# A change to a kernel

A Trainium2 kernel in raw Bass. Each change is traced through the code before it is run; then its result is given, and at the end why.

## The inputs

From the reference program:

~~~python
kernel_name = 'mk_gnn_preln_d4_gnn_r8_098d6d'
~~~

The reference program's inputs, by name, type and shape:

~~~text
x: float32 [6250, 64]
src: int32 [200000]
dst: int32 [200000]
edge_attr_32: float32 [200000, 32]
edge_attr_64: float32 [200000, 64]
edge_weight: float32 [200000]
L0_gnn_u: float32 [16, 1]
L0_gnn_W1: float32 [97, 128]
L0_gnn_b1: float32 [128]
L0_gnn_W2: float32 [128, 64]
L0_gnn_b2: float32 [64]
L1_gnn_W: float32 [128, 64]
L1_gnn_b: float32 [64]
L2_gnn_eps: float32 [1]
L3_gnn_w_msg: float32 [2, 128, 192]
L3_gnn_b_msg: float32 [2, 128]
L3_gnn_w_ih: float32 [2, 192, 128]
L3_gnn_w_hh: float32 [2, 192, 64]
L3_gnn_b_ih: float32 [2, 192]
L3_gnn_b_hh: float32 [2, 192]
~~~

## The kernel

This version passes the check below. Parts that the changes do not touch are left out, as marked.

~~~python
from contextlib import ExitStack
import concourse.bass as bass
from concourse import mybir
from concourse.alu_op_type import AluOpType as ALU
F32 = mybir.dt.float32
BF16 = mybir.dt.bfloat16
FP16 = mybir.dt.float16
I32 = mybir.dt.int32
ACT = mybir.ActivationFunctionType
AX_X = mybir.AxisListType.X
PE, DVE, ACTE = mybir.EngineType.PE, mybir.EngineType.DVE, mybir.EngineType.Activation
SPE = mybir.EngineType.SP
P = 128
N = 6250
E = 200000
EP = 125
NT = E // EP
D = 64
DA = 32
HID = 128
HI = -(-N // P)
# ... lines 22 to 24 left out
WGRP = 4
SLAB_W = 40
# ... lines 27 to 29 left out
NPAD = NWIN * W
NB = NPAD // P
HGRP = 16
TPAD = NT + WGRP
RU = 16
RG = RU // 2
WT = NWIN * RU // NT
QUAD = 4
NG = NT // RG
ROW = DA + 3
TB = -(-NT // P)
TLAST = NT - (TB - 1) * P
KB = -(-NWIN // P)
GT = 16
SG = 2 * HI
ST = SG * GT
SBLK = -(-ST // P)
STAIL = ST - (SBLK - 1) * P
# ... lines 48 to 53 stand in the diff
class Scope(ExitStack):
    spent = []
    made = 0
    def __init__(self, nc, turn=""):
        super().__init__()
        self.nc, self.turn = nc, turn
    def sb(self, name, shape, dt):
        return self.enter_context(self.nc.sbuf_tensor(name + self.turn, shape, dt))
    def ps(self, name, shape, dt=F32):
        return self.enter_context(self.nc.psum_tensor(name + self.turn, shape, dt))
    def sem(self, name):
        Scope.made += 1
        handle = self.nc.alloc_semaphore(f"{name}_{Scope.made}")
        self.spent.append(handle)
        return handle
# ... lines 69 to 72 left out
        self.eng, self.sem, self.n = eng, sem, 0
# ... lines 74 to 84 left out
def prepare_keys(nc, g, src, dst, edge_weight):
    with Scope(nc) as s:
        raw_i = s.sb("raw_i", [EP, 2, NT], I32)
        raw_w = s.sb("raw_w", [EP, NT], F32)
        part_i = s.sb("part_i", [EP, NT], I32)
        tile_i = s.sb("tile_i", [P, 2, TB, EP], I32)
        tile_f = s.sb("tile_f", [P, 2, TB, EP], F32)
        key_i = s.sb("key_i", [EP, 4, NT], I32)
        count_i = s.sb("count_i", [P, NWIN], I32)
        turned = s.ps("turned", [P, 8, 512])
        loaded = s.sem("loaded")
        consts = s.sem("consts")
# ... lines 97 to 107 left out
        def _(act):
            for n, x in enumerate((src, dst)):
                rows = x.rearrange("(t e) -> t e", e=EP)
                full = (TB - 1) * P
                act.dma_start(tile_i[:, n, 0:TB - 1, :],
                              rows[0:full, :].rearrange("(b t) e -> t b e", t=P)).then_inc(loaded, 16)
                act.dma_start(tile_i[0:TLAST, n, TB - 1, :], rows[full:NT, :]).then_inc(loaded, 16)
        @block.gpsimd
        def _(pool):
            pool.iota(count_i[:, :], pattern=[[1, NWIN]], base=0, channel_multiplier=0).then_inc(consts, 1)
            pool.iota(g["rowid_i"][:, :], pattern=[[0, 1]], base=0, channel_multiplier=1).then_inc(consts, 1)
            pool.memset(g["ident"][:, :], 0.0).then_inc(consts, 1)
            pool.memset(g["below"][:, :], 1.0).then_inc(consts, 1)
            pool.memset(g["ones"][:, :], 1.0).then_inc(consts, 1)
            pool.wait_ge(consts, 5)
            pool.affine_select(out=g["ident"][:, :], in_=g["ident"][:, :], compare_op=ALU.not_equal, fill=1.0,
                               base=0, pattern=[[-1, P]], channel_multiplier=1).then_inc(consts, 1)
            pool.affine_select(out=g["below"][:, :], in_=g["below"][:, :], compare_op=ALU.is_gt, fill=0.0,
                               base=0, pattern=[[1, P]], channel_multiplier=-1).then_inc(consts, 1)
            pool.tensor_copy(g["iota"][:, :], count_i[:, 0:512]).then_inc(consts, 1)
            pool.tensor_copy(g["rowid"][:, :], g["rowid_i"][:, :]).then_inc(consts, 1)
            pool.memset(g["mkeys"][:, NT:TPAD], -1.0).then_inc(consts, 1)
            pool.memset(g["lo_tiles"][:, NT:TPAD], 0.0).then_inc(consts, 1)
        @block.tensor
        def _(pe):
            pe.wait_ge(tiles_float, 4)
            pe.wait_ge(consts, 11)
            for n in range(2):
                for b in range(TB):
                    rows = P if b < TB - 1 else TLAST
                    last = nc.tensor.transpose(turned[0:EP, 4 * n + b // 4, (b % 4) * P:(b % 4) * P + rows],
                                               tile_f[0:rows, n, b, :], g["ident"][0:rows, 0:rows])
                last.then_inc(turned_ready, 1)
        @block.vector
        def _(dve):
# ... lines 143 to 148 left out
            dve.wait_ge(consts, 11)
            nc.vector.memset(g["zerob"][:, :], 0.0).then_inc(dve_step, 1)
# ... lines 151 to 159 left out
            step(nc.vector.tensor_single_scalar(part_i[:, :], raw_i[:, 0, :], 7, ALU.arith_shift_right))
# ... lines 161 to 163 left out
            step(nc.vector.tensor_copy(g["iota_rg"][:, :, :], g["iota"][:, 0:P].unsqueeze(2).broadcast_to([P, P, RG])))
# ... lines 165 to 169 left out
            for n in range(2):
                dve.wait_ge(turned_ready, n + 1)
                flat = turned[0:EP, 4 * n:4 * n + 4, :].rearrange("p a b -> p (a b)")
                if n:
                    step(nc.vector.tensor_copy(g["dkey"][:, 0:NT], flat[:, 0:NT]))
                step(nc.vector.tensor_copy(key_i[:, n, :], flat[:, 0:NT]))
            s_i, d_i, u_i, v_i = (key_i[:, n, :] for n in range(4))
            step(nc.vector.tensor_single_scalar(u_i, d_i, 3, ALU.arith_shift_right))
            step(nc.vector.tensor_single_scalar(v_i, d_i, W - 1, ALU.bitwise_and))
            step(nc.vector.tensor_single_scalar(d_i, s_i, 7, ALU.arith_shift_right))
            step(nc.vector.scalar_tensor_tensor(raw_w[:, :], d_i, float(W), v_i, ALU.mult, ALU.add))
# ... lines 181 to 183 left out
def one_hots(nc, g, out_lo, out_hi, n):
    def keys(x, width):
        return x[:, bass.ds(n * RG, RG)].unsqueeze(1).broadcast_to([EP, width, RG])
    nc.vector.tensor_tensor(out_lo, g["iota_rg"][0:EP, :, :], keys(g["lo"], P), ALU.is_equal)
    return nc.vector.tensor_tensor(out_hi, g["iota_rg"][0:EP, 0:HI, :], keys(g["hi"], HI), ALU.is_equal)
def count_sources(nc, g):
    with Scope(nc) as s:
# ... lines 191 to 195 left out
        hist = s.ps("hist", [P, HI])
        sums = s.ps("sums", [P, 2, HI])
# ... lines 198 to 203 left out
        def _(dve):
            step = Serial(dve, dve_step)
            step(nc.vector.memset(zeros[:, :], 0.0))
            with dve.Fori(0, NG // 2) as i:
# ... lines 208 to 212 left out
            step(nc.vector.memset(g["out_deg"][:, HI:NB], 0.0))
# ... lines 214 to 216 left out
            step(nc.vector.tensor_tensor(upto[:, :], upto[:, :], totals[:, :], ALU.subtract))
            step(nc.vector.tensor_tensor(g["start"][:, 0:HI], sums[:, 0, :], upto[:, :], ALU.add))
        @block.tensor
        def _(pe):
            pe.sem_inc(oh_used, 2)
            nc.tensor.matmul(hist[:, :], g["zerob"][:, 0:P], g["zerob"][:, 0:HI], start=True, stop=True)
            with pe.Fori(0, NG // 2) as i:
                for h in range(2):
                    pe.wait_ge(oh_ready, 2 * i + h + 1)
                    for u in range(RG):
                        last = nc.tensor.matmul(hist[:, :], oh_lo[:, h, :, u], oh_hi[:, h, :, u], start=False,
                                                stop=True, skip_group_check=True)
# ... lines 229 to 233 left out
def rank_and_build(nc, g, edge_attr_32, sorted_rows, slabs):
    with Scope(nc) as s:
# ... lines 236 to 243 left out
        place_i = s.sb("place_i", [EP, 2, RG], I32)
        attr = s.sb("attr", [EP, 2, RG, DA], F32)
        rows = s.sb("rows", [EP, 2, RG, ROW], F32)
# ... lines 247 to 251 left out
        turned = s.ps("turned_lo", [P, 2, QUAD, P], BF16)
        part = [s.ps(f"part{b}", [P, HI, W]) for b in range(2)]
        same0 = s.ps("same0", [EP, QUAD * EP])
        same1 = s.ps("same1", [EP, QUAD * EP])
        count_rows = [s.ps(f"count_rows{b}", [EP, 2, HI]) for b in range(2)]
        running = s.ps("running", [P, HI])
# ... lines 258 to 272 left out
        pool_turns = s.sem("pool_turns")
        iota_ready = s.sem("iota_ready")
        keys_ready = s.sem("keys_ready")
        made = s.sem("made")
        used = s.sem("used")
# ... lines 278 to 282 left out
        MOST = NWIN * NT
        RING = 2 * SLAB_W // WT
        attr_in, scattered = (attr0, attr1), (scattered0, scattered1)
# ... lines 286 to 288 left out
        def _(sp):
            sp.sem_inc(slab_free, RING)
            with sp.Fori(0, NG // 2 // RING) as r:
                for k in range(2):
                    with sp.Fori(0, RING // 2) as m:
                        i = r * RING + k * (RING // 2) + m
                        for h in range(2):
                            sp.wait_ge(rows_ready, 2 * i + h + 1)
                            sp.dma_start(attr[:, h].rearrange("p j c -> p (j c)"),
                                         attrs[:, bass.ds((2 * i + h) * RG * DA, RG * DA)]).then_inc(attr_in[h], 16)
                    n = r * 2 + k
                    sp.wait_ge(copied, n * SLAB_W + SLAB_W + 2)
                    sp.dma_start(slabs[bass.ds(r, 1), :, :].rearrange("a p (h c) -> p (a h) c", c=SPAN)
# ... lines 302 to 304 left out
                    sp.sem_inc(slab_free, RING // 2)
        @block.gpsimd
        def _(pool):
            with pool.Fori(0, NG // 2) as i:
                for h in range(2):
                    pool.wait_ge(places_ready, 2 * i + h + 1)
                    pool.wait_ge(rows_ready, 2 * i + h + 3)
                    pool.sem_inc(pool_turns, 1)
                    for u in range(RG):
                        pool.indirect_dma_start(sorted_rows[:, :],
                                                bass.IndirectOffsetOnAxis(ap=place_i[:, h, u:u + 1], axis=0),
                                                rows[:, h, u, :], None).then_inc(scattered[h], 16)
# ... lines 317 to 319 left out
        def _(dve):
# ... lines 321 to 334 left out
            def window(i, j, before, offset):
                base = g["winbase"][0:EP, bass.ds(i * WT + j, 1)]
                with dve.Fori(before[j], before[j + 1]) as v:
                    t = nc.s_assert_within(v * WGRP - offset[j], 0, NT, skip_runtime_bounds_check_because=RANGES)
                    slot = v & 1
                    keys = window_keys[:, bass.ds(slot * WGRP, WGRP)]
                    dve.wait_ge(used, v + 1)
                    nc.vector.tensor_scalar(keys, g["mkeys"][:, bass.ds(t, WGRP)], base, KEY_SCALE,
                                            ALU.subtract, ALU.mult).then_inc(keys_ready, 1)
                    nc.vector.tensor_tensor(
                        low[:, bass.ds(slot * (P * WGRP), P * WGRP)].rearrange("p (a b) -> p a b", b=WGRP),
                        iota_g[0:EP, 0:P, :],
                        g["lo_tiles"][:, bass.ds(t, WGRP)].unsqueeze(1).broadcast_to([EP, P, WGRP]), ALU.is_equal)
                    dve.wait_ge(keys_ready, v + 1)
                    nc.vector.tensor_tensor(
                        high[:, bass.ds(slot * (WGRP * KEYW), WGRP * KEYW)].rearrange("p (a b) -> p a b", b=WGRP),
                        iota_g[0:EP, :, :], keys.unsqueeze(1).broadcast_to([EP, KEYW, WGRP]), ALU.is_equal
                    ).then_inc(made, 1)
            nc.vector.tensor_scalar(iota_g[:, :, :], g["iota"][:, 0:KEYW].unsqueeze(2).broadcast_to([P, KEYW, WGRP]),
                                    KEY_SCALE, None, ALU.mult).then_inc(iota_ready, 1)
            dve.wait_ge(iota_ready, 1)
            dve.sem_inc(placed, 4)
            lo_hi(0, 0)
            mask(0, 0)
            def turn(i, first):
                before, offset = load_ranges(nc, g["win_table"], DVE, i * WT, WT, MOST)
# ... lines 361 to 380 left out
        def _(act):
            act.sem_inc(rows_ready, 2)
            def lo_rows(n, h, q):
                act.wait_ge(turned_ready, n + 1)
                nc.scalar.copy(lo_rows_b[:, h, q], turned[:, q, :, 0:EP])
                nc.scalar.copy(lo_rows_f[:, h, q], turned[:, q, :, 0:EP]).then_inc(lo_rows_ready, 1)
            def window(k, j, before):
                act.wait_ge(used, before[j + 1] + 2)
                nc.scalar.copy(slab[:, :, bass.ds(k * (WT * W) + j * W, W)], part[j % 2][:, :, :]
                               ).then_inc(copied, 1)
            nc.scalar.copy(counts[:, 0, :], g["start"][:, 0:HI]).then_inc(counts_ready, 1)
            for q in range(2):
                lo_rows(0, 0, q)
            def turn(i, k, first):
                before, _ = load_ranges(nc, g["win_table"], ACTE, i * WT, WT, MOST)
                act.wait_ge(slab_free, i + 1)
                for h in range(2):
                    n = 2 * i + h
                    for u in range(RG):
                        act.wait_ge(updated, n * RG + u + 1)
                        nc.scalar.copy(counts[:, (u + 1) % 2, :], running[:, :]).then_inc(counts_ready, 1)
                        if u in (3, 5):
                            lo_rows(n + 1, 1 - h, u // 4)
                        if u == 7:
                            act.wait_ge(attr_in[h], 16 * (i + 1))
# ... lines 406 to 408 left out
                            nc.scalar.copy(rows[:, h, :, DA:ROW],
                                           g["sdw"][:, bass.ds(n * RG, RG), :]).then_inc(rows_ready, 1)
# ... lines 411 to 420 left out
        def _(pe):
            pe.sem_inc(count_rows_ready, 1)
# ... lines 423 to 436 left out
            def chain(n, h, u):
# ... lines 438 to 441 left out
                nc.tensor.matmul(running[:, :], oh_lo[:, h, :, u], oh_hi[:, h, :, u], start=False, stop=True,
                                 skip_group_check=True).then_inc(updated, 1)
# ... lines 444 to 449 left out
            def window(i, j, before):
                out = part[j % 2][:, :, :].rearrange("p a b -> p (a b)")
                pe.wait_ge(copied, i * WT + j + 1)
                nc.tensor.matmul(out, g["zerob"][0:EP, 0:P], g["zerob"][0:EP, 0:KEYW], start=True, stop=True)
                with pe.Fori(before[j], before[j + 1]) as v:
                    slot = v & 1
                    pe.wait_ge(made, v + 1)
# ... lines 457 to 460 left out
                    last.then_inc(used, 1)
            pe.sem_inc(used, 2)
            pe.sem_inc(copied, 2)
# ... lines 464 to 466 left out
            with pe.Fori(0, NG // 2) as i:
                before, _ = load_ranges(nc, g["win_table"], PE, i * WT, WT, MOST)
# ... lines 469 to 478 left out
def scan_sorted(nc, g, sorted_rows, scanned, carries):
    J = 160
    STEPS = NT // J
    with Scope(nc) as s:
        rows = [s.sb(f"scan_rows{b}", [EP, J, ROW], F32) for b in range(2)]
# ... lines 484 to 524 left out
        def _(dve):
# ... lines 526 to 562 left out
            nc.vector.sem_inc(shifted, 1)
# ... lines 564 to 604 left out
def gather_runs(nc, pool, g, scanned, carries, ends, carry_in, sem):
    for b in range(HI):
        pool.indirect_dma_start(ends[:, b, :], None, scanned[:, :],
                                bass.IndirectOffsetOnAxis(ap=g["end_i"][:, b:b + 1], axis=0)).then_inc(sem, 16)
        pool.indirect_dma_start(carry_in[:, b, :], None, carries[:, :],
                                bass.IndirectOffsetOnAxis(ap=g["end_part_i"][:, b:b + 1], axis=0)
                                ).then_inc(sem, 16)
def find_ranges(nc, g, scratch):
    Q = KB + 1
    ROWLEN = Q * P
    with Scope(nc) as s:
        least = s.sb("least", [P, NT], F32)
        greatest = s.sb("greatest", [P, NT], F32)
        count_i = s.sb("tile_count_i", [P, NT], I32)
# ... lines 619 to 628 left out
        steps_i = s.sb("range_steps_i", [1, ROWLEN], I32)
        cum = s.sb("range_cum", [1, ROWLEN], F32)
        zero = s.sb("range_zero", [1, ROWLEN], F32)
        spread = s.ps("spread", [P, 8, 512])
        consts = s.sem("consts")
# ... lines 634 to 641 left out
        def _(pool):
            pool.iota(count_i[:, :], pattern=[[1, NT]], base=0, channel_multiplier=0).then_inc(consts, 1)
            pool.memset(zero[:, :], 0.0).then_inc(consts, 1)
        @block.tensor
        def _(pe):
            for c in range(2):
                for b in range(TB):
                    rows = P if b < TB - 1 else TLAST
                    last = nc.tensor.matmul(spread[:, 4 * c + b // 4, (b % 4) * P:(b % 4) * P + rows],
                                            g["span"][0:rows, c, b:b + 1].broadcast_to([rows, P]),
                                            g["ident"][0:rows, 0:rows], start=True, stop=True)
# ... lines 653 to 658 left out
        def _(dve):
            step = Serial(dve, dve_step)
            for q in range(KB):
                step(nc.vector.tensor_scalar(first_t[:, q:q + 1], g["rowid"][:, :], float(W), float(W * P * q),
                                             ALU.mult, ALU.add))
            step(nc.vector.tensor_scalar(first_t[:, KB:Q], g["rowid"][:, :], float(P), None, ALU.mult))
            step(nc.vector.tensor_scalar(last_t[:, 0:KB], first_t[:, 0:KB], float(W - 1), None, ALU.add))
            step(nc.vector.tensor_scalar(last_t[:, KB:Q], first_t[:, KB:Q], float(P - 1), None, ALU.add))
            dve.wait_ge(consts, 2)
            step(nc.vector.tensor_scalar(up[:, :], count_i[:, :], 1.0, None, ALU.add))
            step(nc.vector.tensor_scalar(down[:, :], count_i[:, :], -1.0, float(NT), ALU.mult, ALU.add))
# ... lines 670 to 680 left out
            dve.sem_inc(ends_ready, 1)
# ... lines 682 to 687 left out
            step(nc.vector.tensor_scalar(steps[:, :], steps[:, :], -float(NT), 1.0, ALU.add, ALU.max))
            step(nc.vector.tensor_scalar(left, left, -1.0, float(NT), ALU.mult, ALU.add))
            step(nc.vector.tensor_scalar(left, left, float(NT - 1), None, ALU.min))
            win, blk = slice(0, NWIN), slice(KB * P, KB * P + NB)
            step(nc.vector.tensor_scalar(steps[:, win], steps[:, win], float(WGRP - 1), None, ALU.add))
            step(nc.vector.tensor_scalar(steps[:, blk], steps[:, blk], float(HGRP - 1), None, ALU.add))
            for part, shift in ((win, 2), (blk, 4)):
                step(nc.vector.tensor_copy(steps_i[:, part], steps[:, part]))
                step(nc.vector.tensor_single_scalar(steps_i[:, part], steps_i[:, part], shift,
                                                    ALU.arith_shift_right))
                step(nc.vector.tensor_copy(steps[:, part], steps_i[:, part]))
            step(nc.vector.tensor_scalar(cum[:, blk], steps[:, blk], -float(HGRP), float(NT), ALU.mult, ALU.add))
            step(nc.vector.tensor_tensor(left[:, blk], left[:, blk], cum[:, blk], ALU.min))
            for part, n, size, table in ((win, NWIN, WGRP, g["win_table"]), (blk, NB, HGRP, g["blk_table"])):
# ... lines 702 to 704 left out
                step(nc.vector.tensor_tensor(cum[:, part], cum[:, part], steps[:, part], ALU.subtract))
                step(nc.vector.scalar_tensor_tensor(table[:, 1:2 * n + 1:2], cum[:, part], float(size), left[:, part],
                                                    ALU.mult, ALU.subtract))
# ... lines 708 to 713 left out
def load_ranges(nc, table, engine, first, count, most):
    _, v = nc.values_load_multi_w_load_instructions(table[0:1, bass.ds(first * 2, 2 * count + 2)], engines=[engine],
                                                    min_val=0, max_val=most, skip_runtime_bounds_check_because=RANGES)
    return [x & ((1 << 20) - 1) for x in v[0::2]], v[1::2]
def split_three(step, nc, out, rest, x):
    step(nc.vector.memset(out[:, :, 3 * D:3 * D + 1], 1.0))
    step(nc.vector.tensor_copy(out[:, :, 0:D], x))
    step(nc.vector.tensor_tensor(rest, x, out[:, :, 0:D], ALU.subtract))
    step(nc.vector.tensor_copy(out[:, :, D:2 * D], rest))
    step(nc.vector.tensor_tensor(rest, rest, out[:, :, D:2 * D], ALU.subtract))
    step(nc.vector.tensor_copy(out[:, :, 2 * D:3 * D], rest))
def sum_over_sources(nc, turn, slabs, parts, sums):
# ... lines 726 to 730 left out
    with Scope(nc, turn) as s:
# ... lines 732 to 734 left out
        bank = [s.ps(f"sum_bank{b}", [P, PART]) for b in range(BLOCKS)]
# ... lines 736 to 743 left out
        def _(sp):
            with sp.Fori(0, TURNS) as n:
                for k in range(PIECES):
                    sp.wait_ge(piece_used, n * PIECES + k + 1)
                    sp.dma_start(piece[k][:, :, :].rearrange("p a b -> p (a b)"),
                                 slabs[bass.ds(n, 1), :, k * PH * SPAN:(k + 1) * PH * SPAN]
                                 .rearrange("a p c -> p (a c)")).then_inc(piece_in[k], 16)
        @block.tensor
        def _(pe):
            pe.sem_inc(piece_used, PIECES)
            pe.sem_inc(copied, BLOCKS)
            with pe.Fori(0, TURNS) as n:
# ... lines 756 to 769 left out
                pe.sem_inc(piece_used, 1)
        @block.scalar
        def _(act):
            act.sem_inc(added, 2)
            with act.Fori(0, TURNS // 2) as i:
                for c in range(2 * BLOCKS):
# ... lines 776 to 778 left out
                    nc.scalar.copy(three[:, c % 2, :], bank[c % BLOCKS][:, :]).then_inc(copied, 1)
        @block.vector
        def _(dve):
            with dve.Fori(0, TURNS // 2) as i:
                for c in range(2 * BLOCKS):
                    n = i * (2 * BLOCKS) + c
                    t = three[:, c % 2, :]
                    out = sums[:, bass.ds(n * (D + 1), D + 1)]
# ... lines 787 to 794 left out
def layer_norm_relu(step, nc, act_sqrt, g, out, tmp, col):
# ... lines 796 to 799 left out
    step(nc.vector.tensor_tensor(out[:, :, :], x, wide(mean), ALU.subtract))
# ... lines 801 to 806 left out
def edge_statistics_layer(nc, g, scanned, carries, sorted_keys, x_in, u, w1, b1, w2, b2):
    NF = 3 * DA
    with Scope(nc) as s:
# ... lines 810 to 823 left out
        pads = s.sb("key_pads", [1, 3, ST * P - E], F32)
        lasts = s.sb("lasts", [1, ST], I32)
        keys_turned = [s.ps(f"keys_turned{b}", [P, 4, P]) for b in range(2)]
# ... lines 827 to 829 left out
        keys_ready = s.sem("keys_ready")
        keys_copied = s.sem("keys_copied")
        turned = [s.ps(f"feats_turned{b}", [NF, 4, P]) for b in range(2)]
        ps_hidden = [s.ps(f"ps_hidden{b}", [HID, 512]) for b in range(2)]
        ps_out = [s.ps(f"ps_out{b}", [P, 8, D]) for b in range(2)]
        loaded = s.sem("loaded")
        gathered = s.sem("gathered")
# ... lines 837 to 848 left out
        KQ = -(-SBLK // 4)
# ... lines 850 to 853 left out
        def _(sp):
            for c, name in enumerate(("src_sorted", "dst_sorted", "w_sorted")):
                two_parts(sp, sorted_keys[c, 0:E].rearrange("(p j) -> p j", p=EP), g[name][:, :], keys_stored)
            sp.wait_ge(pads_ready, 3)
            sp.dma_start(sorted_keys[:, E:ST * P].unsqueeze(0), pads[:, :, :]).then_inc(keys_stored, 16)
            sp.wait_ge(keys_stored, 7 * 16)
            for c in range(3):
                rows = sorted_keys[c, :].rearrange("(t e) -> t e", e=P)
                whole = (SBLK - 1) * P
                sp.dma_start(key_rows[:, c, 0:SBLK - 1, :], rows[0:whole, :].rearrange("(b t) e -> t b e", t=P)
                             ).then_inc(keys_loaded, 16)
                sp.dma_start(key_rows[0:STAIL, c, SBLK - 1, :], rows[whole:ST, :]).then_inc(keys_loaded, 16)
# ... lines 866 to 875 left out
        def _(pool):
            gather_runs(nc, pool, g, scanned, carries, ends, carry_in, gathered)
        @block.vector
        def _(dve):
            step = Serial(dve, dve_step)
            for c, value in enumerate((float(DUMMY), 0.0, 0.0)):
# ... lines 882 to 891 left out
            for c, name in enumerate(("src_rows", "dst_rows", "w_rows")):
                for q in range(KQ):
                    k, first = KQ * c + q, 4 * q * P
                    cols = min(4 * P, ST - first)
                    dve.wait_ge(keys_ready, k + 1)
                    nc.vector.tensor_copy(g[name][:, first:first + cols],
                                          keys_turned[k % 2][:, :, :].rearrange("p a b -> p (a b)")[:, 0:cols]
                                          ).then_inc(keys_copied, 1)
            for q in range(KQ):
                k, first = 3 * KQ + q, 4 * q * P
                cols = min(4 * P, ST - first)
                dve.wait_ge(keys_ready, k + 1)
                nc.vector.tensor_copy(lasts[:, first:first + cols],
                                      keys_turned[k % 2][0:1, :, :].rearrange("p a b -> p (a b)")[:, 0:cols]
# ... lines 906 to 915 stand in the diff
            step(nc.vector.tensor_tensor(carry_in[:, :, :], carry_in[:, :, :], wide(g["spans"][:, :]), ALU.mult))
            step(nc.vector.tensor_tensor(total, ends[:, :, DA:], carry_in[:, :, DA:], ALU.add))
            step(nc.vector.tensor_tensor(total, total, wide(g["has_out"][:, :], DA), ALU.mult))
            step(nc.vector.tensor_tensor(mean, total, wide(inv[:, :], DA), ALU.mult))
            step(nc.vector.tensor_tensor(most, carry_in[:, :, 0:DA], wide(off[:, :], DA), ALU.add))
            step(nc.vector.tensor_tensor(most, most, ends[:, :, 0:DA], ALU.max))
            nc.vector.tensor_tensor(most, most, wide(g["has_out"][:, :], DA), ALU.mult).then_inc(feats_ready, 1)
            for c in range(OC):
                n = min(8, HI - 8 * c)
                dve.wait_ge(out_ready, c + 1)
# ... lines 926 to 928 left out
        def _(act):
            act.wait_ge(bias_ready, 1)
            def copy(c):
                n = min(4, HI - 4 * c)
                act.wait_ge(turned_ready, c + 1)
                nc.scalar.copy(feats_t[:, c * 512:c * 512 + n * P].rearrange("p (a b) -> p a b", b=P),
                               turned[c % 2][:, 0:n, :]).then_inc(turned_copied, 1)
            copy(0)
            for c in range(CH):
                if c + 1 < CH:
                    copy(c + 1)
# ... lines 940 to 944 left out
        def _(pe):
# ... lines 946 to 952 left out
            for c in range(3):
                for q in range(KQ):
# ... lines 955 to 957 left out
                    for b in key_blocks(q):
                        rows = P if b < SBLK - 1 else STAIL
                        last = nc.tensor.transpose(keys_turned[k % 2][:, b % 4, 0:rows], key_rows[0:rows, c, b, :],
                                                   g["ident"][0:rows, 0:rows])
                    last.then_inc(keys_ready, 1)
            for q in range(KQ):
                k, first = 3 * KQ + q, 4 * q * P
                cols = min(4 * P, ST - first)
                pe.wait_ge(keys_copied, k - 1)
                nc.tensor.matmul(keys_turned[k % 2][0:1, :, :].rearrange("p a b -> p (a b)")[:, 0:cols],
                                 g["ident"][:, P - 1:P], g["src_rows"][:, first:first + cols], start=True, stop=True
                                 ).then_inc(keys_ready, 1)
# ... lines 970 to 984 left out
                    pe.wait_ge(added, c - 1)
                for a in range(n):
                    b = 8 * c + a
                    last = nc.tensor.matmul(ps_out[c % 2][:, a, :], hidden[:, b * P:(b + 1) * P], w2_sb[:, :],
                                            start=True, stop=True)
                last.then_inc(out_ready, 1)
def kept(nc, ctx, g):
    for name, shape, dt in (
        ("ident", [P, P], F32), ("identb", [P, P], BF16), ("below", [P, P], F32), ("belowb", [P, P], BF16),
        ("ones", [P, P], F32), ("zerob", [P, 512], BF16), ("iota", [P, 512], FP16), ("rowid", [P, 1], F32),
# ... lines 995 to 1001 stand in the diff
        g[name] = ctx.enter_context(nc.sbuf_tensor(name, shape, dt))
def kept_to_rank(nc, ctx, g):
    for name, shape, dt in (("winbase", [P, NWIN], F32), ("mkeys", [EP, TPAD], F32), ("lo_tiles", [EP, TPAD], BF16),
                            ("sdw", [EP, NT, 3], F32), ("lo", [EP, NT + RG], FP16), ("hi", [EP, NT + RG], FP16),
                            ("iota_rg", [P, P, RG], FP16)):
        g[name] = ctx.enter_context(nc.sbuf_tensor(name, shape, dt))
def normalise(nc, g, turn, h, parts=None, by_degree=None):
    with Scope(nc, turn) as s:
        tmp = s.sb("norm_tmp", [P, HI, D], F32)
# ... lines 1011 to 1017 left out
        def _(dve):
            step = Serial(dve, dve_step)
            def roots():
                dve.sem_inc(var_ready, 1)
# ... lines 1022 to 1029 left out
            elif parts is not None:
# ... lines 1031 to 1037 left out
def convolution_layer(nc, g, slabs, w, b):
    CH = -(-HI // 4)
    with Scope(nc) as keep:
# ... lines 1041 to 1043 left out
        sums = keep.sb("conv_sums", [P, NB * (D + 1)], F32)
        normalise(nc, g, "_conv", h, parts, rs)
        sum_over_sources(nc, "_conv", slabs, parts, sums)
        with Scope(nc) as s:
# ... lines 1048 to 1053 left out
            turned = [s.ps(f"conv_turned{k}", [P, 512]) for k in range(2)]
            own = [s.ps(f"conv_own{k}", [P, 4, D]) for k in range(2)]
# ... lines 1056 to 1093 left out
            def _(act):
                act.wait_ge(deg_ready, 1)
                nc.scalar.activation(factor[:, :], deg[:, :], ACT.Sqrt).then_inc(root_ready, 1)
                for c in range(CH):
# ... lines 1098 to 1101 left out
                    nc.scalar.copy(ht[:, c % 2, 0:n], turned[c % 2][:, 0:n]).then_inc(turned_copied, 1)
            @block.vector
            def _(dve):
# ... lines 1105 to 1115 left out
                dve.wait_ge(loaded, 2 * 16)
                step(nc.vector.tensor_tensor(x[:, :, :], x[:, :, :], b_row[:, :].unsqueeze(1).broadcast_to([P, HI, D]),
                                             ALU.add))
                for c in range(CH):
                    n = min(4, HI - 4 * c)
                    blocks = slice(4 * c, 4 * c + n)
                    dve.wait_ge(ready, c + 1)
                    nc.vector.tensor_tensor(x[:, blocks, :], x[:, blocks, :], own[c % 2][:, 0:n, :], ALU.add
                                            ).then_inc(added, 1)
def sum_messages(nc, g, table, agg, edge_attr_64):
# ... lines 1126 to 1142 stand in the diff
        hot_ready = s.sem("hot_ready")
# ... lines 1144 to 1152 stand in the diff
        block = s.block()
        attr_rows = edge_attr_64.rearrange("(t e) f -> e t f", e=EP)
# ... lines 1155 to 1272 stand in the diff
        agg = keep.sb("weighted_agg", [P, HI * D], F32)
        normalise(nc, g, "_weighted", h)
        with Scope(nc) as s:
            stored = s.sem("table_stored")
            block = s.block()
            @block.sync
            def _(sp):
                sp.dma_start(table[:, :].rearrange("(b p) f -> p b f", p=P), h[:, :, :]).then_inc(stored, 16)
                sp.wait_ge(stored, 16)
        sum_messages(nc, g, table, agg, edge_attr_64)
        with Scope(nc) as s:
# ... lines 1284 to 1292 left out
            def _(dve):
                step = Serial(dve, dve_step)
                step(nc.vector.tensor_tensor(x[:, :, :], x[:, :, :], agg[:, :].rearrange("p (b f) -> p b f", f=D), ALU.add))
# ... lines 1296 to 1307 left out
def turn_weights(nc, g, w_msg, b_msg, w_ih, w_hh, b_ih, b_hh, weights):
    with Scope(nc) as s:
# ... lines 1310 to 1313 left out
        turned = [[s.ps(f"weights_turned{t}_{k}", [P, 2, P]) for k in range(4)] for t in range(2)]
# ... lines 1315 to 1370 left out
def gated_update(nc, g, t, h, sums, w_ds, we, w_in, w_hid):
    CH = -(-HI // 4)
    PAIRS = -(-HI // 2)
    with Scope(nc, f"_round{t}") as s:
# ... lines 1375 to 1382 left out
        ps_h = s.ps("ps_ht", [D, 4, P])
        ps_c = s.ps("ps_ct", [P, 4, P])
        ps_e = s.ps("ps_et", [D + 1, 4, P])
        ps_a = s.ps("ps_at", [P, 512])
        gates = [s.ps(f"ps_gates{k}", [P, 2, 4 * D]) for k in range(4)]
# ... lines 1388 to 1408 left out
        def _(pe):
# ... lines 1410 to 1423 left out
            for c in range(CH):
# ... lines 1425 to 1435 left out
                for p in pairs(c):
                    if p >= 4:
                        pe.wait_ge(pre_ready, p - 3)
                    for k in range(paired(p)):
# ... lines 1440 to 1442 left out
                        last = nc.tensor.matmul(gates[p % 4][:, k, 0:3 * D], at[:, c % 2, col:col + P], w_in[:, :],
                                                start=False, stop=True, skip_group_check=True)
                    last.then_inc(gates_ready, 1)
        @block.scalar
        def _(act):
            def copy(c):
                n = blocks(c)
                act.wait_ge(turned_ready, c + 1)
                if c >= 2:
                    act.wait_ge(gates_ready, 2 * c - 2)
                for out, bank, rows in ((ht, ps_h, D), (et, ps_e, D + 1)):
                    last = nc.scalar.copy(out[0:rows, c % 2, 0:n * P].rearrange("p (a b) -> p a b", b=P), bank[:, 0:n, :])
                last.then_inc(copied_act, 1)
# ... lines 1456 to 1465 left out
            copy(0)
            for c in range(CH):
                if c + 1 < CH:
                    copy(c + 1)
# ... lines 1470 to 1475 left out
        def _(dve):
# ... lines 1477 to 1489 left out
            def copy(c):
                n = blocks(c)
                dve.wait_ge(turned_ready, c + 1)
                if c >= 2:
                    dve.wait_ge(sum_ready, c - 1)
                nc.vector.tensor_copy(ct[:, c % 2, 0:n * P].rearrange("p (a b) -> p a b", b=P), ps_c[:, 0:n, :]
                                      ).then_inc(copied_dve, 1)
# ... lines 1497 to 1502 left out
            def update(p):
# ... lines 1504 to 1506 left out
                step(nc.vector.tensor_tensor(d, state, new[:, p % 2, 0:n, :], ALU.subtract))
# ... lines 1508 to 1511 left out
            copy(0)
            for c in range(CH):
# ... lines 1514 to 1520 left out
                if c + 1 < CH:
                    copy(c + 1)
# ... lines 1523 to 1527 left out
def gated_layer(nc, g, slabs, w_msg, b_msg, w_ih, w_hh, b_ih, b_hh, out):
    with Scope(nc) as keep:
# ... lines 1530 to 1536 left out
        for t in range(2):
            with Scope(nc, f"_round{t}") as s:
                sums = s.sb("gated_sums", [P, NB * (D + 1)], F32)
# ... lines 1540 to 1557 left out
def gnn_kernel(nc, x, src, dst, edge_attr_32, edge_attr_64, edge_weight, u, w1, b1, w2, b2, conv_w, conv_b, eps,
# ... lines 1559 to 1563 left out
    sorted_rows = nc.dram_tensor("sorted_rows", [E, ROW], F32)
    scanned = nc.dram_tensor("scanned", [E, D], F32)
    carries = nc.dram_tensor("carries", [EP, D], F32)
    table = nc.dram_tensor("feature_table", [HI * P, D], F32)
    sorted_keys = nc.dram_tensor("sorted_keys", [3, ST * P], F32)
# ... lines 1569 to 1607 left out
~~~

## The check

Each version is built for the chip and then run in the instruction-level simulator with its race detector on. The run must end, and the outputs must be finite and agree with the reference within bounds. A version can fail by a data race, a semaphore race, a deadlock, NaN or inf, wrong values, a read of memory that it has not written, or a refusal by the build. The simulator fills memory that was never written with NaN and refuses most reads of bytes that still belong to an earlier tile.

## Change 1, to the kernel above

~~~diff
--- before.py
+++ after.py
@@ -48,6 +48,9 @@
 DUMMY = HI * P - 1
 RING = 8
 VT = 4
+SW = 64
+WB = P // SW
+SHIFT = SW.bit_length() - 1
 HUGE = 3.0e38
 KEY_SCALE = 1.0 / 8
 RANGES = "the ranges are worked out within the tiles"
@@ -906,10 +909,11 @@
                                       ).then_inc(keys_copied, 1)
             step(nc.vector.memset(g["turn_table"][:, 0:RING], 0))
             dve.wait_ge(keys_copied, 4 * KQ)
-            step(nc.vector.tensor_single_scalar(g["turn_table"][:, RING:RING + SG], lasts[:, GT - 1:ST:GT], 7,
-                                                ALU.arith_shift_right))
-            step(nc.vector.tensor_copy(g["src_table"][:, 0:HI], g["start"][0:1, 0:HI]))
-            step(nc.vector.memset(g["src_table"][:, HI:HI + 1], E))
+            step(nc.vector.tensor_single_scalar(g["turn_table"][:, RING:RING + SG], lasts[:, GT - 1:ST:GT],
+                                                SHIFT, ALU.arith_shift_right))
+            for w in range(WB):
+                step(nc.vector.tensor_copy(g["src_table"][:, w:WB * HI:WB], g["start"][w * SW:w * SW + 1, 0:HI]))
+            step(nc.vector.memset(g["src_table"][:, WB * HI:WB * HI + 1], E))
             step(nc.vector.tensor_single_scalar(g["src_table"][:, :], g["src_table"][:, :], 9, ALU.arith_shift_right))
             dve.wait_ge(gathered, 16 * 2 * HI)
             total, most, mean = (feats[:, :, c * DA:(c + 1) * DA] for c in range(3))
@@ -995,7 +999,7 @@
         ("rowid_i", [P, 1], I32), ("dkey", [EP, NT], F32),
         ("span", [P, 2, TB], F32), ("out_deg", [P, NB], F32), ("start", [P, NB], F32),
         ("src_rows", [P, ST], F32), ("dst_rows", [P, ST], I32), ("w_rows", [P, ST], F32),
-        ("turn_table", [1, SG + 8], I32), ("src_table", [1, HI + 1], I32),
+        ("turn_table", [1, SG + 8], I32), ("src_table", [1, WB * HI + 1], I32),
         ("end_i", [P, HI], I32), ("end_part_i", [P, HI], I32), ("has_out", [P, HI], F32), ("spans", [P, HI], F32),
         ("x", [P, HI, D], F32), ("win_table", [1, 2 * NWIN + 2], I32), ("blk_table", [1, 2 * NB + 2], I32),
     ):
@@ -1126,17 +1130,14 @@
     MOST = NB * NT
     HALF = HGRP // 2
     with Scope(nc) as s:
-        index = [s.sb(f"gather_index{b}", [P, GT], I32) for b in range(RING)]
         got = s.sb("gathered_rows", [P, RING * GT * D], F32)
-        hot_src = [s.sb(f"hot_src{j}", [P, P], F32) for j in range(VT)]
-        iota_n = s.sb("iota_n", [P, HI * P], F32)
-        attr = [s.sb(f"attr_half{b}", [EP, HALF, D + 1], F32) for b in range(2)]
-        keys = s.sb("block_keys", [EP, HGRP], F32)
+        hot_src = [s.sb(f"hot_src{j}", [P, SW], F32) for j in range(VT)]
+        attr = s.sb("attr_rows", [EP, 2 * HGRP * (D + 1)], F32)
+        attr_tiles = attr[:, :].rearrange("e (t f) -> e t f", f=D + 1)
         hot = s.sb("block_hot", [EP, HGRP, P], F32)
-        base = s.sb("block_base", [P, NB], F32)
+        iota_b = s.ps("iota_block", [P, P])
         total = s.ps("block_total", [P, D + 1])
-        ps_agg = s.ps("ps_agg", [P, D])
-        index_ready = s.sem("index_ready")
+        ps_agg = [s.ps(f"ps_agg{w}", [SW, D]) for w in range(WB)]
         gathered = [s.sem(f"gathered{b}") for b in range(RING)]
         landed = s.sem("landed")
         iota_ready = s.sem("iota_ready")
@@ -1144,9 +1145,9 @@
         hot_used = s.sem("hot_used")
         agg_copied = s.sem("agg_copied")
         pool_turns = s.sem("pool_turns")
+        sp_turns = s.sem("sp_turns")
         consts = s.sem("block_consts")
         attr_in = [s.sem(f"attr_in{b}") for b in range(2)]
-        keys_ready = s.sem("keys_ready")
         made = s.sem("made")
         used = s.sem("used")
         copied = s.sem("copied")
@@ -1155,118 +1156,115 @@
         LANDED = 16 * GT
         FREE = GT * RING + VT
         def visits(engine, i):
-            _, v = nc.values_load_multi_w_load_instructions(g["src_table"][0:1, bass.ds(i, 2)], engines=[engine],
-                                                            min_val=0, max_val=E // (VT * P),
+            _, v = nc.values_load_multi_w_load_instructions(g["src_table"][0:1, bass.ds(i * WB, WB + 1)],
+                                                            engines=[engine], min_val=0, max_val=E // (VT * P),
                                                             skip_runtime_bounds_check_because=RANGES)
             return [x & 1023 for x in v]
         @block.gpsimd
         def _(pool):
-            pool.iota(iota_n[:, :], pattern=[[1, HI * P]], base=0, channel_multiplier=0,
-                      allow_small_or_imprecise_dtypes=True).then_inc(iota_ready, 1)
-            def group(n, r, k, first=False):
-                _, v = nc.values_load_multi_w_load_instructions(g["turn_table"][0:1, bass.ds(n, 1)],
-                                                                engines=[mybir.EngineType.Pool], min_val=0,
-                                                                max_val=HI - 1, skip_runtime_bounds_check_because=RANGES)
-                pool.wait_ge(hot_used, GT * n + VT * (v[0] & 63) + GT + VT)
-                pool.sem_inc(pool_turns, 1)
-                pool.tensor_copy(index[k][:, :], g["dst_rows"][:, bass.ds(n * GT, GT)]).then_inc(index_ready, 1)
-                pool.wait_ge(index_ready, n + 1)
-                pool.sem_inc(pool_turns, 1)
+            for n in range(SG):
+                k = n % RING
+                if n >= RING:
+                    _, v = nc.values_load_multi_w_load_instructions(g["turn_table"][0:1, n:n + 1],
+                                                                    engines=[mybir.EngineType.Pool], min_val=0,
+                                                                    max_val=HI * WB - 1,
+                                                                    skip_runtime_bounds_check_because=RANGES)
+                    pool.wait_ge(hot_used, GT * n + VT * (v[0] & 127) + GT + VT)
+                    pool.sem_inc(pool_turns, 1)
                 for j in range(GT):
+                    t = n * GT + j
                     pool.indirect_dma_start(got[:, (k * GT + j) * D:(k * GT + j + 1) * D], None, table[:, :],
-                                            bass.IndirectOffsetOnAxis(ap=index[k][:, j:j + 1], axis=0)
+                                            bass.IndirectOffsetOnAxis(ap=g["dst_rows"][:, t:t + 1], axis=0)
                                             ).then_inc(gathered[k], 16)
-                if k:
-                    pool.wait_ge(gathered[k - 1], LANDED * (r + 1))
-                elif not first:
-                    pool.wait_ge(gathered[RING - 1], LANDED * r)
+                if n:
+                    pool.wait_ge(gathered[(n - 1) % RING], LANDED * ((n - 1) // RING + 1))
                 pool.sem_inc(landed, 1)
-            for k in range(RING):
-                group(k, 0, k, True)
-            with pool.Fori(1, SG // RING) as r:
-                for k in range(RING):
-                    group(r * RING + k, r, k)
-            for k in range(SG % RING):
-                group(SG - SG % RING + k, SG // RING, k)
-            pool.wait_ge(gathered[SG % RING - 1], LANDED * (SG // RING + 1))
+            pool.wait_ge(gathered[(SG - 1) % RING], LANDED * ((SG - 1) // RING + 1))
             pool.sem_inc(landed, 1)
         @block.scalar
         def _(act):
             with act.Fori(0, HI) as i:
+                v = visits(ACTE, i)
+                for w in range(WB):
+                    rows = slice(w * SW, (w + 1) * SW)
+                    act.wait_ge(hot_used, (v[w + 1] + i * WB + w + 1) * VT + FREE)
+                    nc.scalar.copy(agg[rows, bass.ds(i * D, D)], ps_agg[w][:, :]).then_inc(agg_copied, 1)
                 before, _ = load_ranges(nc, g["blk_table"], ACTE, i, 1, MOST)
-                act.wait_ge(used, before[1] * HGRP + HGRP)
+                act.wait_ge(used, before[1] * HGRP + 2 * HGRP)
                 nc.scalar.copy(g["attr_sum"][:, bass.ds(i * (D + 1), D + 1)], total[:, :]).then_inc(copied, 1)
-                v = visits(ACTE, i)
-                act.wait_ge(hot_used, (v[1] + i + 1) * VT + FREE)
-                nc.scalar.copy(agg[:, bass.ds(i * D, D)], ps_agg[:, :]).then_inc(agg_copied, 1)
         @block.vector
         def _(dve):
-            for b in range(2):
-                nc.vector.memset(attr[b][:, :, D:D + 1], 1.0).then_inc(consts, 1)
-            nc.vector.tensor_scalar(base[:, :], g["iota"][:, 0:NB], float(P), None, ALU.mult).then_inc(consts, 1)
-            dve.wait_ge(consts, 3)
-            dve.wait_ge(iota_ready, 1)
-            dve.sem_inc(made, HGRP)
+            nc.vector.memset(attr_tiles[:, :, D:D + 1], 1.0).then_inc(consts, 1)
+            nc.vector.tensor_copy(iota_b[:, :], g["iota"][:, 0:P]).then_inc(iota_ready, 1)
             with dve.Fori(0, HI) as i:
+                v = visits(DVE, i)
+                dve.wait_ge(iota_ready, i + 1)
+                for w in range(WB):
+                    with dve.Fori(v[w], v[w + 1] + 1) as q:
+                        t = nc.s_assert_within(q * VT, 0, ST - VT, skip_runtime_bounds_check_because=RANGES)
+                        n = q + i * WB + w
+                        for j in range(VT):
+                            dve.wait_ge(hot_used, n * VT + FREE - VT + j + 1)
+                            nc.vector.tensor_scalar(hot_src[j][:, :], iota_b[:, w * SW:(w + 1) * SW],
+                                                    g["src_rows"][:, bass.ds(t + j, 1)],
+                                                    g["w_rows"][:, bass.ds(t + j, 1)],
+                                                    ALU.is_equal, ALU.mult).then_inc(hot_ready, 1)
                 before, offset = load_ranges(nc, g["blk_table"], DVE, i, 1, MOST)
-                with dve.Fori(before[0], before[1]) as v:
-                    t = nc.s_assert_within(v * HGRP - offset[0], 0, NT - HGRP, skip_runtime_bounds_check_because=RANGES)
-                    dve.wait_ge(made, v * HGRP + HGRP)
-                    nc.vector.tensor_scalar(keys[:, :], g["dkey"][:, bass.ds(t, HGRP)], base[0:EP, bass.ds(i, 1)], None,
-                                            ALU.subtract).then_inc(keys_ready, 1)
-                    dve.wait_ge(keys_ready, v + 1)
+                with dve.Fori(before[0], before[1]) as n:
+                    t = nc.s_assert_within(n * HGRP - offset[0], 0, NT - HGRP, skip_runtime_bounds_check_because=RANGES)
                     for j in range(HGRP):
-                        dve.wait_ge(used, v * HGRP + j + 1)
-                        nc.vector.tensor_scalar(hot[:, j, :], iota_n[0:EP, 0:P], keys[:, j:j + 1], None, ALU.is_equal
-                                                ).then_inc(made, 1)
-                first, last = visits(DVE, i)
-                with dve.Fori(first, last + 1) as q:
-                    t = nc.s_assert_within(q * VT, 0, ST - VT, skip_runtime_bounds_check_because=RANGES)
-                    v = q + i
-                    for j in range(VT):
-                        dve.wait_ge(hot_used, v * VT + FREE - VT + j + 1)
-                        nc.vector.tensor_scalar(hot_src[j][:, :], iota_n[:, bass.ds(i * P, P)],
-                                                g["src_rows"][:, bass.ds(t + j, 1)], g["w_rows"][:, bass.ds(t + j, 1)],
-                                                ALU.is_equal, ALU.mult).then_inc(hot_ready, 1)
+                        dve.wait_ge(used, n * HGRP + HGRP + j + 1)
+                        nc.vector.tensor_scalar(hot[:, j, :], iota_b[0:EP, :], g["dkey"][:, bass.ds(t + j, 1)], None,
+                                                ALU.is_equal).then_inc(made, 1)
+                dve.wait_ge(made, before[1] * HGRP)
+                nc.vector.tensor_scalar(iota_b[:, :], iota_b[:, :], float(P), None, ALU.add).then_inc(iota_ready, 1)
         @block.tensor
         def _(pe):
-            pe.sem_inc(used, HGRP)
+            pe.sem_inc(used, 2 * HGRP)
             pe.sem_inc(copied, 1)
-            pe.sem_inc(agg_copied, 1)
+            pe.sem_inc(agg_copied, WB)
             pe.sem_inc(hot_used, FREE)
             with pe.Fori(0, HI) as i:
+                v = visits(PE, i)
+                for w in range(WB):
+                    rows = slice(w * SW, (w + 1) * SW)
+                    pe.wait_ge(agg_copied, i * WB + w + 1)
+                    nc.tensor.matmul(ps_agg[w][:, :], g["zerob"][:, 0:SW], g["zerob"][:, 0:D], start=True, stop=True)
+                    with pe.Fori(v[w], v[w + 1] + 1) as q:
+                        n = q + i * WB + w
+                        pe.wait_ge(landed, (q >> 2) + 2)
+                        for j in range(VT):
+                            pe.wait_ge(hot_ready, n * VT + j + 1)
+                            nc.tensor.matmul(ps_agg[w][:, :], hot_src[j][:, :],
+                                             got[:, bass.ds(((q & (RING * GT // VT - 1)) * VT + j) * D, D)],
+                                             start=False, stop=True, skip_group_check=True).then_inc(hot_used, 1)
                 before, _ = load_ranges(nc, g["blk_table"], PE, i, 1, MOST)
                 pe.wait_ge(copied, i + 1)
                 nc.tensor.matmul(total[:, :], g["zerob"][0:EP, 0:P], g["zerob"][0:EP, 0:D + 1], start=True, stop=True)
-                with pe.Fori(before[0], before[1]) as v:
+                with pe.Fori(before[0], before[1]) as n:
                     for j in range(HGRP):
                         if j % HALF == 0:
-                            pe.wait_ge(attr_in[j // HALF], v * 16 + 16)
-                        pe.wait_ge(made, v * HGRP + HGRP + j + 1)
-                        nc.tensor.matmul(total[:, :], hot[:, j, :], attr[j // HALF][:, j % HALF, :],
+                            pe.wait_ge(attr_in[j // HALF], n * 16 + 32)
+                        pe.wait_ge(made, n * HGRP + j + 1)
+                        nc.tensor.matmul(total[:, :], hot[:, j, :],
+                                         attr[:, bass.ds(((n & 1) * HGRP + j) * (D + 1), D + 1)],
                                          start=False, stop=True, skip_group_check=True).then_inc(used, 1)
-                first, last = visits(PE, i)
-                pe.wait_ge(agg_copied, i + 1)
-                nc.tensor.matmul(ps_agg[:, :], g["zerob"][:, 0:P], g["zerob"][:, 0:D], start=True, stop=True)
-                with pe.Fori(first, last + 1) as q:
-                    v = q + i
-                    pe.wait_ge(landed, (q >> 2) + 2)
-                    for j in range(VT):
-                        pe.wait_ge(hot_ready, v * VT + j + 1)
-                        nc.tensor.matmul(ps_agg[:, :], hot_src[j][:, :],
-                                         got[:, bass.ds(((q & (RING * GT // VT - 1)) * VT + j) * D, D)], start=False, stop=True,
-                                         skip_group_check=True).then_inc(hot_used, 1)
         @block.sync
         def _(sp):
-            sp.wait_ge(consts, 2)
+            sp.wait_ge(consts, 1)
+            for k in range(2):
+                sp.sem_inc(attr_in[k], 16)
             with sp.Fori(0, HI) as i:
                 before, offset = load_ranges(nc, g["blk_table"], SPE, i, 1, MOST)
-                with sp.Fori(before[0], before[1]) as v:
-                    t = nc.s_assert_within(v * HGRP - offset[0], 0, NT - HGRP, skip_runtime_bounds_check_because=RANGES)
+                with sp.Fori(before[0], before[1]) as n:
+                    t = nc.s_assert_within(n * HGRP - offset[0], 0, NT - HGRP, skip_runtime_bounds_check_because=RANGES)
                     for k in range(2):
-                        sp.wait_ge(used, v * HGRP + (k + 1) * HALF)
-                        sp.dma_start(attr[k][:, :, 0:D], attr_rows[:, bass.ds(t + k * HALF, HALF), :]
-                                     ).then_inc(attr_in[k], 16)
+                        sp.wait_ge(used, n * HGRP + (k + 1) * HALF)
+                        sp.sem_inc(sp_turns, 1)
+                        sp.wait_ge(attr_in[k], n * 16 + 16)
+                        sp.sem_inc(sp_turns, 1)
+                        sp.dma_start(attr_tiles[:, bass.ds((n & 1) * HGRP + k * HALF, HALF), 0:D],
+                                     attr_rows[:, bass.ds(t + k * HALF, HALF), :]).then_inc(attr_in[k], 16)
 def weighted_layer(nc, g, table, eps, edge_attr_64):
     with Scope(nc) as keep:
         h = keep.sb("weighted_h", [P, HI, D], F32)
~~~

### Trace

1. The diff by hunk.
 - New constants: SW=64, WB=2, SHIFT=6.
 - In `edge_statistics_layer`, `turn_table` is shifted by 6 instead of 7, and `src_table` is filled from partitions 0 and 64 of `start`.
 - `kept` widens `src_table` to 2*49+1 = 99.
 - `sum_messages` buffers: `index`, `iota_n`, `keys` and `base` go. `hot_src` narrows to [128,64]. `attr` becomes one buffer of 32 rows. `iota_b` is new in PSUM. `ps_agg` becomes two [64,64] banks.
 - Semaphores: `index_ready` and `keys_ready` go, and `sp_turns` arrives.
 - `visits` loads three values.
 - Pool: fully unrolled over SG=98, gathering straight from `dst_rows`.
 - ACT, DVE, PE: aggregation now comes before attributes, in two half windows.
 - SP: double-buffered attributes with a self-wait on `attr_in`.

2. Sizes. HI=49, ST=98*16=1568, RING=8, VT=4, FREE=132. E>>9 = 390. `iota_n` alone was 49*128*4 = 25088 B, while `attr` grows from 4160 to 8320 B, so SBUF use falls. PSUM now holds four small tensors. Do they share a bank? In the earlier code ACT could copy `total` while PE started `ps_agg`, with nothing ordering the two. `rank_and_build` also names exactly eight PSUM tensors at a time, small ones among them, in its printed lines. Both fit one bank per tensor, and four banks fit in eight.

3. The table. `tensor_copy(g["src_table"][:, w:WB * HI:WB], g["start"][w * SW:w * SW + 1, 0:HI])`: slices 0:98:2 and 1:98:2 each have 49 elements, and the source has 49. The input starts at partition 64 and the output at 0, both quadrant starts, with a single input, so the two-input quadrant hang cannot arise. `below` keeps 1 where column > partition, an exclusive prefix, so `start[64,b]` is the count of edges with source below 128b+64. Entry 98 is E, and the shift by 9 covers all 99. `bass.ds(i * WB, WB + 1)` at i=48 reads 96..98, in bounds. Each write goes through `step`.

4. Do half-window visits number without gaps? Window m visits q from table[m] to table[m+1] inclusive, with n = q+m. The next window begins at n = table[m+1]+m+1, the previous last plus one. For i=0, w=0, with table 0,4: n=0..4. For w=1, q starts at 4 and n=5. The last is n = 390+97. t = 1560 ≤ 1564. Contiguous.

5. Pool reuse. Group n overwrites group n-8, whose last window is `turn_table[n]`, stored from RING on. Its final visit is q=4(n-8)+3 in that window, so completion means FREE+(4(n-8)+4+win)*4 = 16n+20+4win. The wait is `GT * n + VT * (v[0] & 127) + GT + VT` = 16n+4win+20. Equal. The mask 127 covers 97. A later window cannot revisit that q, since its start lies past the group's last key. The first eight groups need no wait because `got` is fresh.

6. Landing. Iteration n waits for group n-1 and then increments `landed`, so 98 increments plus the last give 99. PE at q=390 waits (390>>2)+2 = 99. At q=0 it waits 2, given in iteration 1 after `gathered[0]` reaches 256. Only the full count of sixteen DMAs is waited on. A slot's next round is issued after that wait on the same queue. Group g is released in iteration g+1, which needs only group g-7 consumed, so no cycle forms.

7. Indices straight from `dst_rows[:, t:t + 1]`: I32 [P,1], written by the key loop in an earlier scope and never rewritten here. The removed copy and its `index_ready` wait leave together. The 90 unrolled `values_load` calls raise a question about registers on Pool. How the builder frees them is not printed and the Trainium skill does not say, so this remains a residual risk.

8. `iota_b`. DVE copies the FP16 iota to a 4-byte PSUM tensor, a legal PSUM write. The DVE ops have one tensor input from PSUM, and their pointer scalars are in SBUF F32. RAW: `iota_ready` is i+1 at the top of turn i, from the copy and then i adds. The add rewrites the bank in place after `dve.wait_ge(made, before[1] * HGRP)`, which covers every `hot` instruction. DVE is strict FIFO, so the earlier `hot_src` reads are done too. At turn i the values are 128i+column, against absolute `src_rows` and `dkey`, so dropping `base` is consistent. All are exact in fp32.

9. `hot_src` slots. At visit n DVE waits n*4+128+j+1, which is 132+(n-1)*4+j+1, the prior matmul of slot j. PE waits `hot_ready` n*4+j+1. `got` slot (q&31)*4+j equals the tile modulo 128. All agree.

10. `ps_agg`. PE for window m waits `agg_copied` m+1 with 2 given at the start: window 2 needs 3, meaning one copy, of window 0, the same bank. ACT waits (v[w+1]+m+1)*4+132, that window's final matmul. The lhsT is [128,64], the output 64 partitions, and the zero matmul with start=True sets all 64 columns of both quadrants. ACT copies PSUM partitions 0–63 into `agg` 0–63 and 64–127. Both are quadrant starts of 64 rows, so all of `agg` is written.

11. Attributes. `used` starts at 32. DVE waits n*16+16+j+1, the matmul of visit n-1, as `hot` is single. SP waits n*16+8(k+1), the half k of visit n-2, right for slot n&1. ACT waits before[1]*16+32. PE waits `made` n*16+j+1, with no starting credit now and none given.

12. `attr_in` starts with `sp.sem_inc(attr_in[k], 16)`. The skill's DMA page asks for a DMA semaphore that is 0 at first use; is a wait met by the wrong increment here? At n=0 SP's wait 16 is met by its own earlier increment, before any DMA is issued. PE's wait 32 needs that and the full DMA. At n=1 SP waits 32 before issuing, so only one DMA is ever in flight per semaphore, and a partial count cannot meet a multiple of 16. The sum is unambiguous. A check for a zero start is not shown by any line, so this is a small risk.

13. The ones column. The memset of `attr_tiles[:, :, D:D+1]` reaches PE through `consts`, SP's `wait_ge(consts, 1)`, the DMA and `attr_in`. It covers all 32 rows, and the DMA writes only 0:D. No unwritten read.

14. Engine order. ACT, DVE and PE all take window 0, window 1, then attributes. DVE's attribute work for turn i waits on PE's earlier work only. SP and Pool run ahead on their own counts. No cycle.

15. Weighing: no fault found. The remaining doubts are Pool registers over 90 loads and the nonzero DMA semaphore. The riskiest new access is the in-place add on `iota_b`, closed by `dve.wait_ge(made, before[1] * HGRP)`. The forecast is that the version will pass.

Verdict before the run: it passes the check (chance of passing: 77 in 100).

### Result

The version passed the check. It also gave the right result on a Trainium2 chip.

## Why change 1 passed

A near version failed with a semaphore race:

~~~text
SemaphoreRace: PE (I-12506) waits for semaphore $119 attr_in0_111 >= 16, which can be met by SP (I-12755) (incremented it to 16) and also by SP (I-12755) (incremented it to 32): on hardware the wait may pass after either.
~~~

From that version to this one:

~~~diff
--- before.py
+++ after.py
@@ -1146,4 +1146,5 @@
         agg_copied = s.sem("agg_copied")
         pool_turns = s.sem("pool_turns")
+        sp_turns = s.sem("sp_turns")
         consts = s.sem("block_consts")
         attr_in = [s.sem(f"attr_in{b}") for b in range(2)]
@@ -1216,4 +1217,5 @@
                         nc.vector.tensor_scalar(hot[:, j, :], iota_b[0:EP, :], g["dkey"][:, bass.ds(t + j, 1)], None,
                                                 ALU.is_equal).then_inc(made, 1)
+                dve.wait_ge(made, before[1] * HGRP)
                 nc.vector.tensor_scalar(iota_b[:, :], iota_b[:, :], float(P), None, ALU.add).then_inc(iota_ready, 1)
         @block.tensor
@@ -1243,5 +1245,5 @@
                     for j in range(HGRP):
                         if j % HALF == 0:
-                            pe.wait_ge(attr_in[j // HALF], n * 16 + 16)
+                            pe.wait_ge(attr_in[j // HALF], n * 16 + 32)
                         pe.wait_ge(made, n * HGRP + j + 1)
                         nc.tensor.matmul(total[:, :], hot[:, j, :],
@@ -1251,4 +1253,6 @@
         def _(sp):
             sp.wait_ge(consts, 1)
+            for k in range(2):
+                sp.sem_inc(attr_in[k], 16)
             with sp.Fori(0, HI) as i:
                 before, offset = load_ranges(nc, g["blk_table"], SPE, i, 1, MOST)
@@ -1257,4 +1261,7 @@
                     for k in range(2):
                         sp.wait_ge(used, n * HGRP + (k + 1) * HALF)
+                        sp.sem_inc(sp_turns, 1)
+                        sp.wait_ge(attr_in[k], n * 16 + 16)
+                        sp.sem_inc(sp_turns, 1)
                         sp.dma_start(attr_tiles[:, bass.ds((n & 1) * HGRP + k * HALF, HALF), 0:D],
                                      attr_rows[:, bass.ds(t + k * HALF, HALF), :]).then_inc(attr_in[k], 16)
~~~

The place most easily broken is the double-buffered attribute load. With two row slots, SP's wait `sp.wait_ge(used, n * HGRP + (k + 1) * HALF)` lets SP issue the DMA of visit n while that of visit n-1 on the same `attr_in[k]` may still be in flight.

The near version had only that wait. Its message shows the result: PE's wait for `attr_in0_111 >= 16` could be met by the increment to 16 or by the one to 32, both from SP's I-12755.

The DMA page gives the chip's rule: two DMAs in flight on one semaphore can reach a count of 16 before the first has fully landed.

This version adds `sp.wait_ge(attr_in[k], n * 16 + 16)` before each issue. The initial `sp.sem_inc(attr_in[k], 16)` lets n=0 pass, and PE's wait moves to `n * 16 + 32`. Visit 1's DMA is issued only at 32, after visit 0 has fully landed, so one DMA per semaphore is in flight.

The near version also lacked `dve.wait_ge(made, before[1] * HGRP)` before the in-place add on `iota_b`. The message does not name that pair, and its effect alone was not run.

The trace in hindsight. Step 12 decided it: SP's self-wait leaves "only one DMA is ever in flight per semaphore", which is the defect the near version's message names. Step 8 closed the `iota_b` add on the new `made` wait.

Step 8 adds "DVE is strict FIFO, so the earlier `hot_src` reads are done too". That holds: the `made` wait covers `hot` instructions that stand after those reads in the same in-order queue. It needs at least one attribute visit in each turn, which `find_ranges` gives by raising every step count to at least 1 (`1.0, ALU.add, ALU.max`) before rounding it up to visits; the lines that sum the counts are left out.

Step 2 rested on one bank per tensor, which it inferred from the earlier code and from the eight PSUM tensors of `rank_and_build`. The result settles the Pool register doubt of step 7 and the nonzero start of `attr_in`, here raised by `sem_inc` before the first DMA.

To carry over. When a single DMA buffer becomes two slots that still share one semaphore, check that the issuing queue waits for the previous DMA's full count, or for work that follows the consumer's wait on that count, before the next issue, and that consumers' counts include any starting credit.
